# A change to a kernel

A Trainium2 kernel in raw Bass. Each change is traced through the code before it is run; then its result is given, and at the end why.

## The inputs

From the reference program:

~~~python
kernel_name = 'mk_sandwich_d1_jaxref_r8_e53ea6'
~~~

The reference program's inputs, by name, type and shape:

~~~text
L0_attn_x: float32 [8, 1024, 128]
L0_attn_Wq: float32 [1024, 128]
L0_attn_Wk: float32 [1024, 128]
L0_attn_Wv: float32 [2048, 128]
L0_attn_Wb: float32 [16, 128]
L0_attn_Wa: float32 [16, 128]
L0_attn_A_log: float32 [16]
L0_attn_dt_bias: float32 [16]
L0_attn_Wo: float32 [128, 2048]
L0_attn_conv_q: float32 [1024, 4]
L0_attn_conv_k: float32 [1024, 4]
L0_attn_conv_v: float32 [2048, 4]
L0_ffn_W_r: float32 [128, 128]
L0_ffn_W_k: float32 [128, 128]
L0_ffn_W_v: float32 [128, 128]
L0_ffn_mu_r: float32 [128]
L0_ffn_mu_k: float32 [128]
~~~

## The kernel

This version passes the check below. Parts that the changes do not touch are left out, as marked.

~~~python
import numpy as np
import concourse.bass as bass
from concourse import mybir
from contextlib import ExitStack
F32 = mybir.dt.float32
ALU = mybir.AluOpType
ACT = mybir.ActivationFunctionType
P = 128
NB = 8
T = 1024
D = 128
H = 16
# ... lines 13 to 16 left out
NC = T // C
# ... lines 18 to 21 left out
NT = T // P
# ... lines 23 to 27 left out
HALF = ((0, 64), (64, 128))
# ... lines 29 to 32 left out
K_ID, K_LE, K_GT, K_BD, K_ONE, K_MGT, K_MLE, K_XI = 0, 128, 256, 384, 512, 640, 704, 768
# ... lines 34 to 51 left out
        self.sem, self.per = sem, per
# ... lines 53 to 55 left out
def build(nc, x, wtab, wo, wab, hcol, cst, wf, mu, out):
    with ExitStack() as ctx:
        def sb(name, cols, dt=F32):
            return ctx.enter_context(nc.sbuf_tensor(name, [P, cols], dt))
        def sig(name, per=1):
            return Signal(ctx.enter_context(nc.semaphore(name)), per)
# ... lines 62 to 67 left out
        acc5 = accT[:].rearrange("p (j e q d) -> p j e q d", j=NT, e=2, q=4)
# ... lines 69 to 78 left out
        BD = {n: sb(n, NB * P) for n in ("KB", "QG", "PT", "NM", "Z", "X0", "X", "Y", "KT")}
        Vt = sb("Vt", NB * P)
        Rr = sb("Rr", NB * P)
# ... lines 82 to 100 left out
        def bd(n):
            return BD[n][:].rearrange("p (b c) -> p b c", b=NB)
        ps = ctx.enter_context(nc.psum_tensor("ps", [P, 8 * 512], F32))
        def bank(i, n=1):
            return ps[:, i * 512:(i + n) * 512]
        def kc(o, n=P):
            return k_all[:, o:o + n]
        ident = kc(K_ID)
        unit = lambda t, b: t[:, b * P:(b + 1) * P]
# ... lines 110 to 119 left out
        stats = sig("stats")
# ... lines 121 to 132 left out
        xt = [KBuf for KBuf in (BD["KB"], BD["QG"])]
        xn = [BD["PT"], BD["NM"]]
        wab_s = cv[:, 0:64]
        la = Vt
        be = Rr
        tmp = [U, S]
        x_tok = x.rearrange("b (j p) d -> b p j d", p=P)
        pairs = [(b // 2, b % 2) for b in range(NB)]
        with nc.Block() as block:
            @block.sync
            def _(sp):
# ... lines 144 to 148 left out
                for b in range(NB):
                    if b >= 2:
                        sp.wait_ge(x_free.sem, b - 1)
                    sp.dma_start(xt[b % 2][:].rearrange("p (j d) -> p j d", j=NT), x_tok[b]).then_inc(xt_in[b % 2].sem, 16)
            @block.gpsimd
            def _(pool):
# ... lines 155 to 160 left out
                for n in ("Z", "X0", "X", "Y", "KT"):
                    nc.gpsimd.memset(BD[n][:], 0.0).then_inc(bd_zero.sem, 1)
# ... lines 163 to 167 left out
                for n in ("KB", "QG", "PT", "NM"):
                    nc.gpsimd.memset(BD[n][:], 0.0).then_inc(bd_zero.sem, 1)
                pool.wait_ge(bd_zero.sem, len(BD))
            @block.vector
            def _(dve):
                chain = [0]
                def then(ins):
                    chain[0] += 1
                    ins.then_inc(dchain.sem, 1)
                    dve.wait_ge(dchain.sem, chain[0])
                for b in range(NB):
                    src = xt[b % 2][:].rearrange("p (j d) -> p j d", j=NT)
                    dst = xn[b % 2][:].rearrange("p (j d) -> p j d", j=NT)
                    dve.wait_ge(xt_in[b % 2].sem, 16 * (b // 2 + 1))
                    st = small[:, 0:6 * NT].rearrange("p (j k) -> p j k", j=NT)
                    ag = small[:, 64:64 + 2 * NT].rearrange("p (j k) -> p j k", j=NT)
                    for j in range(NT):
                        last = nc.vector.bn_stats(st[:, j, :], src[:, j, :])
                    then(last)
                    for j in range(NT):
                        last = nc.vector.bn_aggr(ag[:, j, :], st[:, j, :])
                    last.then_inc(stats.sem, 1)
                    dve.wait_ge(rstd_s.sem, b + 1)
                    then(nc.vector.reciprocal(small[:, 96:96 + NT], small[:, 88:88 + NT]))
                    if b >= 2:
                        dve.wait_ge(xn_tr.sem, b - 1)
                    for j in range(NT):
                        last = nc.vector.tensor_scalar(dst[:, j, :], src[:, j, :], ag[:, j, 0:1], small[:, 96 + j:97 + j],
                                                       ALU.subtract, ALU.mult)
                        if j == NT - 1:
# ... lines 198 to 201 left out
                raw = bank(0, 4).rearrange("p (n k) -> p n k", k=16)
                for hp in range(HP):
                    nc.vector.tensor_scalar(la[:, hp * P:(hp + 1) * P], raw[:, :, hp], hc[:, hp:hp + 1], None, ALU.add)
# ... lines 205 to 207 left out
                then(nc.vector.tensor_scalar(tmp[0][:], la[:], 0.0, None, ALU.max))
                dve.wait_ge(a_step.sem, 1)
                then(nc.vector.tensor_tensor(tmp[0][:], tmp[0][:], tmp[1][:], ALU.add))
                for hp in range(HP):
                    last = nc.vector.tensor_scalar(la[:, hp * P:(hp + 1) * P], tmp[0][:, hp * P:(hp + 1) * P],
                                                   hc[:, 8 + hp:9 + hp], -1.0, ALU.mult, ALU.mult)
                then(last)
                la4 = la[:].rearrange("p (h c b) -> p h c b", h=HP, c=NC)
                nc.vector.memset(la4[0:1, :, 0, :], RESET)
                then(nc.vector.memset(la4[64:65, :, 0, :], RESET))
                dve.sem_inc(v_step.sem, 1)
                then(nc.vector.tensor_scalar(be[:], be[:], 1.0, None, ALU.add))
                then(nc.vector.reciprocal(tmp[1][:], be[:]))
                then(nc.vector.tensor_scalar(be[:], tmp[1][:], 2.0, None, ALU.mult))
# ... lines 222 to 225 left out
                nc.vector.tensor_scalar(tp[:, :, 8:16], v8(be), -1.0, None, ALU.mult)
                dve.wait_ge(cexp.sem, 1)
                nc.vector.scalar_tensor_tensor(tr[:, :, 0:4], v8(tmp[0])[:, :, 0:4], -1.0, v8(be)[:, :, 0:4], ALU.mult, ALU.mult)
                dve.wait_ge(cexp.sem, 2)
                nc.vector.scalar_tensor_tensor(tr[:, :, 4:8], tr[:, :, 4:8], -1.0, v8(be)[:, :, 4:8], ALU.mult, ALU.mult)
                then(nc.vector.memset(S[:], 0.0))
            @block.scalar
            def _(act):
                act.wait_ge(zeroed.sem, 6)
                for b in range(NB):
                    act.wait_ge(stats.sem, b + 1)
                    ag = small[:, 64:64 + 2 * NT].rearrange("p (j k) -> p j k", j=NT)
                    nc.scalar.activation(small[:, 88:88 + NT], ag[:, :, 1], ACT.Sqrt, bias=eps[:, 0:1]).then_inc(rstd_s.sem, 1)
                    act.wait_ge(xn_tr.sem, b + 1)
                    nc.scalar.activation(xnT3[:, b, HALO:HALO + T], bank(4 + 2 * (b % 2), 2), ACT.Copy).then_inc(xn_ev.sem, 1)
# ... lines 241 to 243 left out
                def then(ins):
                    steps[0] += 1
                    ins.then_inc(rstd_v.sem, 1)
                    act.wait_ge(rstd_v.sem, steps[0])
                then(nc.scalar.activation(tmp[1][:], la[:], ACT.Abs))
                then(nc.scalar.activation(tmp[1][:], tmp[1][:], ACT.Exp, scale=-1.0))
                then(nc.scalar.activation(tmp[1][:], tmp[1][:], ACT.Ln, bias=1.0))
                then(nc.scalar.activation(hc[:, 8:16], hc[:, 8:16], ACT.Exp))
                nc.scalar.activation(be[:], be[:], ACT.Exp, scale=-1.0).then_inc(a_step.sem, 1)
                tp = tabP[:].rearrange("p (n k) -> p n k", k=24)
                tr = tabR[:].rearrange("p (n k) -> p n k", k=16)
                p8 = lambda i: bank(i, 2).rearrange("p (n k) -> p n k", k=8)
                act.wait_ge(cum.sem, 1)
                nc.scalar.activation(tmp[0][:], bank(0, 2), ACT.Exp).then_inc(cexp.sem, 1)
                p4 = lambda i: bank(i).rearrange("p (n k) -> p n k", k=4)
# ... lines 259 to 263 left out
            def _(pe):
                pe.wait_ge(c_in.sem, C_IN)
                for b in range(NB + 1):
                    if b < NB:
# ... lines 268 to 270 left out
                        for j in range(NT):
                            last = nc.tensor.transpose(unit(ps, 16 + 8 * (b % 2) + j), unit(xn[b % 2], j), ident)
                        last.then_inc(xn_tr.sem, 1)
                    if b:
                        pe.wait_ge(xn_ev.sem, b)
                        for c in range(NC):
                            for h in range(2):
                                o = (c * NB + b - 1) * 16
                                last = nc.tensor.matmul(ps[64 * h:64 * h + 64, o:o + 16],
# ... lines 280 to 285 left out
                for k in range(2):
                    nc.tensor.matmul(bank(k), kc(K_LE), la[:, k * 512:(k + 1) * 512], start=True, stop=True)
                    nc.tensor.matmul(bank(4 + k), kc(K_BD), la[:, k * 512:(k + 1) * 512], start=True, stop=True)
                nc.tensor.matmul(bank(2), kc(K_GT), la3[:, :, 0:4], start=True, stop=True)
                for a, z in HALF:
                    up = slice(64 - a, 128 - a)
                    nc.tensor.matmul(bank(3)[up], k_all[a:z, K_GT + a:K_GT + z], la3[a:z, :, 4:8], start=True, stop=True)
                    last = nc.tensor.matmul(bank(6)[up], k_all[a:z, K_LE + a:K_LE + z], la3[a:z, :, 4:8], start=True, stop=True)
# ... lines 294 to 378 left out
        pj = bank(0, 2).rearrange("p (b t) -> p b t", b=NB)
# ... lines 380 to 384 left out
        osq = BD["KB"]
        yt = (half(BD["X"], 1), half(BD["Y"], 1))
# ... lines 387 to 405 left out
        def pair(bk, o=0):
            return bank(bk, 2).rearrange("p (g n) -> p g n", g=2)[:, :, o:o + 4 * C]
        def tiny(bk):
            return bank(bk, 2).rearrange("p (g n) -> p g n", g=2)[:, :, 0:4]
# ... lines 410 to 424 left out
        def pe_dec(pe, n):
            pe.wait_ge(lm_ok.sem, lm_ok.at(n))
            pe.sem_inc(pe_go.sem, 1)
            for i, o in enumerate((K_LE, K_GT)):
                for cls in range(2):
                    for a, z in HALF:
                        c = (PB["dec"] + cls) * 512 + i * 4 * C
                        last = nc.tensor.matmul(ps[place(cls, a), c:c + 4 * C], k_all[a:z, o + a:o + z],
                                                Lm[a:z, i * 512 + cls * 4 * C:i * 512 + (cls + 1) * 4 * C], start=True, stop=True)
            last.then_inc(dec_mm.sem, 1)
        def pe_nk(pe, n):
            pe.wait_ge(sq_k.sem, sq_k.at(n))
            pe.sem_inc(pe_go.sem, 1)
            for i in range(4):
                for cls in range(2):
                    for a, z in HALF:
                        last = nc.tensor.matmul(ps[place(cls, a), (PB["nk"] + cls) * 512 + i:(PB["nk"] + cls) * 512 + i + 1],
# ... lines 442 to 444 left out
        def pe_nq(pe, n):
            pe.wait_ge(sq_q.sem, sq_q.at(n))
            pe.sem_inc(pe_go.sem, 1)
            for i in range(4):
                for h, (a, z) in enumerate(HALF):
                    last = nc.tensor.matmul(ps[:, (PB["nq"] + h) * 512 + i:(PB["nq"] + h) * 512 + i + 1],
                                            sq_qt[a:z, i * P:(i + 1) * P], k_all[a:z, K_BD + a:K_BD + a + 1], start=True, stop=True)
            last.then_inc(nq_mm.sem, 1)
        def pe_gram_k(pe, n):
            pe.wait_ge(silu_k.sem, silu_k.at(n))
            pe.sem_inc(pe_go.sem, 1)
            for i in range(4):
                for cls in range(2):
                    for a, z in HALF:
                        kb = blk64(sl, CLASSES[cls][i], a)
                        last = nc.tensor.matmul(ps[place(cls, a), col64(PB["gk"], cls, i)], kb, kb, start=True, stop=True)
            last.then_inc(gram_k.sem, 1)
        def pe_gram_p(pe, n):
# ... lines 463 to 465 left out
            for i in range(4):
                for cls in range(2):
                    for a, z in HALF:
                        last = nc.tensor.matmul(ps[place(cls, a), col64(PB["gp"], cls, i)], blk64(sl, CLASSES[cls][i], a),
                                                blk64(half(sl, 1), CLASSES[cls][i], a), start=True, stop=True)
            last.then_inc(gram_p.sem, 1)
        def pe_ktr(pe, n):
            pe.wait_ge(silu_k.sem, silu_k.at(n))
            pe.sem_inc(pe_go.sem, 1)
            for i in range(4):
                for cls in range(2):
                    for a, z in HALF:
                        last = nc.tensor.matmul(ps[place(cls, a), col64(PB["ktr"], cls, i)], blk64(sl, CLASSES[cls][i], a),
                                                k_all[a:z, K_ID + a:K_ID + z], start=True, stop=True)
            last.then_inc(k_tr.sem, 1)
        def pe_vtr(pe, m):
            pe.wait_ge(silu_v.sem, silu_v.at(m))
            for b in range(NB):
                last = nc.tensor.transpose(unit(ps, 4 * PB["vtr"] + b), sv[:, b * P:(b + 1) * P], ident)
            last.then_inc(v_tr.sem, 1)
        def pe_y(pe, m, l):
# ... lines 487 to 492 left out
            for i in range(4):
                for cls in range(2):
                    for a, z in HALF:
                        b = CLASSES[cls][i]
                        last = nc.tensor.matmul(ps[place(cls, a), col64(PB["y1" if l else "y0"], cls, i)], blk64(BD["NM"], b, a),
                                                blk64(BD["Z"], b, a), start=True, stop=True)
            last.then_inc(y_mm.sem, 1)
        def pe_x(pe, m):
            pe.wait_ge(z_ok.sem, z_ok.at(m, 1))
            pe.sem_inc(pe_go.sem, 1)
            for i in range(4):
                for cls in range(2):
                    for a, z in HALF:
                        last = nc.tensor.matmul(ps[place(cls, a), col64(PB["x"], cls, i)], blk64(BD["Z"], CLASSES[cls][i], a),
                                                k_all[a:z, K_ID + a:K_ID + z], start=True, stop=True)
            last.then_inc(x_mm.sem, 1)
        def pe_z(pe, m, l):
# ... lines 510 to 515 left out
            for i in range(4):
                for cls in range(2):
                    for a, z in HALF:
                        b = CLASSES[cls][i]
                        q = place(cls, a)
                        last = nc.tensor.matmul(ps[a:z, col64(PB["z1" if l else "z0"], cls, i)],
                                                BD["X" if l else "X0"][q, b * C:(b + 1) * C],
                                                BD["Y"][q, b * C:(b + 1) * C], start=True, stop=True)
            last.then_inc(z_mm.sem, 1)
        def pe_ks(pe, m):
# ... lines 526 to 530 left out
            for i in range(4):
                for cls in range(2):
                    for a, z in HALF:
                        b = CLASSES[cls][i]
                        last = nc.tensor.matmul(ps[place(cls, a), col128(PB["ks"], cls, i)], blk64(sl, b, a), unit(S, b)[a:z],
                                                start=True, stop=True)
            last.then_inc(ks_mm.sem, 1)
        def pe_u(pe, m, g):
# ... lines 539 to 541 left out
            for i in range(4):
                for a, z in HALF:
                    b = CLASSES[g][i]
                    last = nc.tensor.matmul(ps[a:z, col128(PB["u"], g, i)], blk64(BD["Z"], b, a), unit(Rr, b)[a:z],
                                            start=True, stop=True)
            last.then_inc(u_mms[g].sem, 1)
        def o_cols(h, b, d):
            return ps[d:d + 64, (PB["o"] + h) * 512 + b * C:(PB["o"] + h) * 512 + (b + 1) * C]
        def o_part(b, st, cls):
            for h, (a, z) in enumerate(HALF):
                for d in (0, 64):
                    if st:
                        last = nc.tensor.matmul(o_cols(h, b, d), S[a:z, b * P + d:b * P + d + 64], blk64(BD["QG"], b, a),
                                                start=(b == 0), stop=False)
                    else:
                        last = nc.tensor.matmul(o_cols(h ^ cls, b, d), U[a:z, b * P + d:b * P + d + 64], blk64(BD["PT"], b, a),
# ... lines 558 to 579 left out
        def pe_ds(pe, m):
# ... lines 581 to 584 left out
            for i in range(4):
                for cls in range(2):
                    for a, z in HALF:
                        b = CLASSES[cls][i]
                        last = nc.tensor.matmul(ps[place(cls, a), col128(PB["ds"], cls, i)], blk64(BD["KT"], b, a), unit(U, b)[a:z],
                                                start=True, stop=True)
            last.then_inc(ds_mm.sem, 1)
        def pe_ms(pe, m):
            pe.wait_ge(osq_ok.sem, osq_ok.at(m))
            pe.sem_inc(pe_go.sem, 1)
            for h in range(2):
                for i in range(4):
                    last = nc.tensor.matmul(ps[:, (PB["ms"] + h) * 512 + i:(PB["ms"] + h) * 512 + i + 1],
                                            osq[:, h * 512 + i * P:h * 512 + (i + 1) * P], kc(K_ONE, 1), start=True, stop=True)
            last.then_inc(ms_mm.sem, 1)
        def pe_wo(pe, m):
# ... lines 601 to 603 left out
            for h in range(2):
                for i in range(4):
                    last = nc.tensor.matmul(ps[:, col128(PB["wo"], h, i)], oo[:, h * 512 + i * P:h * 512 + (i + 1) * P],
                                            wo_s[:, h * D:(h + 1) * D], start=True, stop=True)
            last.then_inc(wo_mm.sem, 1)
        def act_tap0(act, n, j):
# ... lines 610 to 617 left out
            nc.scalar.activation(cv4[:, j], pj[:, :, 0:C], ACT.Copy, scale=tap(j, 0)).then_inc(tap0[j].sem, 1)
        def act_exp(act, n):
# ... lines 620 to 623 left out
            nc.scalar.activation(ex[:, 0:1024].rearrange("p (i g n) -> p g i n", i=2, g=2),
                                 bank(PB["dec"], 2).rearrange("p (g i n) -> p g i n", g=2, i=2), ACT.Exp).then_inc(dec_ex.sem, 1)
# ... lines 626 to 633 left out
        def act_sq_k(act, n):
# ... lines 635 to 637 left out
            nc.scalar.activation(sq_kt, half(sl, 0), ACT.Square).then_inc(sq_k.sem, 1)
# ... lines 639 to 650 left out
        def act_v(act, m):
# ... lines 652 to 656 left out
            for b in range(NB):
                last = nc.scalar.activation(unit(Vt, b), unit(ps, 4 * PB["vtr"] + b), ACT.Copy, scale=rv[:, b:b + 1])
            last.then_inc(v_ok.sem, 1)
        def act_x(act, m):
# ... lines 661 to 663 left out
            nc.scalar.activation(two(half(BD["X"], 0)), pair(PB["x"]), ACT.Copy).then_inc(x_ok.sem, 1)
        def act_y(act, m, l):
# ... lines 666 to 670 left out
            nc.scalar.activation(two(half(BD["Y"], 0)), pair(PB["y1" if l else "y0"]), ACT.Copy).then_inc(y_ok.sem, 1)
        def act_z1(act, m):
            act.wait_ge(z_mm.sem, z_mm.at(m))
            zp = pair(PB["z1"]).rearrange("p g (b c) -> p g b c", b=4)
            zs = two(half(BD["Z"], 0)).rearrange("p g (b c) -> p g b c", b=4)
# ... lines 676 to 678 left out
        def act_u(act, m, g):
# ... lines 680 to 683 left out
            nc.scalar.activation(half(U, g), bank(PB["u"] + g), ACT.Copy).then_inc(u_oks[g].sem, 1)
        def act_osq(act, m):
# ... lines 686 to 688 left out
            nc.scalar.activation(osq[:], bank(PB["o"], 2), ACT.Square).then_inc(osq_ok.sem, 1)
        def act_oc(act, m):
# ... lines 691 to 693 left out
            nc.scalar.activation(oo[:], bank(PB["o"], 2), ACT.Copy).then_inc(oc_ok.sem, 1)
        def act_yr(act, m):
# ... lines 696 to 699 left out
            for h in range(2):
                for i in range(4):
                    last = nc.scalar.activation(yt[h][:, i * D:(i + 1) * D], ps[:, col128(PB["wo"], h, i)], ACT.Copy,
                                                scale=ro[:, 4 * h + i:4 * h + i + 1])
# ... lines 704 to 709 left out
        def act_rv_exp(act, n):
            act.wait_ge(rv_ln.sem, rv_ln.at(n))
            nc.scalar.activation(rv, rv, ACT.Exp, scale=-0.5).then_inc(rv_ok.sem, 1)
# ... lines 713 to 715 left out
        def act_ro_exp(act, m):
            act.wait_ge(ro_ln.sem, ro_ln.at(m))
            nc.scalar.activation(ro, ro, ACT.Exp, scale=-0.5).then_inc(ro_ok.sem, 1)
# ... lines 719 to 724 left out
        def dve_conv(dve, n, j, lo=1, hi=TAPS):
            for k in range(lo, hi):
# ... lines 727 to 730 left out
                nc.vector.scalar_tensor_tensor(cv4[:, j], pj[:, :, k:k + C], tap(j, k), cv4[:, j],
                                               ALU.mult, ALU.add).then_inc(conv[j].sem, 1)
# ... lines 733 to 738 left out
        def dve_r2(dve, n):
# ... lines 740 to 743 left out
            nc.vector.reciprocal(r2, n2).then_inc(r2_ok.sem, 1)
        def dve_nqs(dve, n):
# ... lines 746 to 748 left out
            nc.vector.tensor_scalar(nqs.rearrange("p (g k) -> p g k", g=2), tiny(PB["nq"]), EPS_L2 * EPS_L2, EPS_RMS,
                                    ALU.max, ALU.mult).then_inc(nqs_ok.sem, 1)
        def dve_ro_in(dve, m):
# ... lines 752 to 755 left out
            nc.vector.tensor_tensor(ro.rearrange("p (g k) -> p g k", g=2), tiny(PB["ms"]),
                                    nqs.rearrange("p (g k) -> p g k", g=2), ALU.add).then_inc(ro_in.sem, 1)
        def dve_n(dve, n):
# ... lines 759 to 763 left out
            nc.vector.tensor_tensor(two(Nd[:]), pair(PB["gk"]), two(exN), ALU.mult).then_inc(nd_ok.sem, 1)
        def dve_p(dve, n):
# ... lines 766 to 769 left out
            nc.vector.tensor_tensor(two(half(BD["PT"], 0)), pair(PB["gp"]), two(exP), ALU.mult).then_inc(pt_ok.sem, 1)
        def dve_k(dve, n):
# ... lines 772 to 774 left out
            nc.vector.tensor_tensor(two(half(BD["KT"], 0)).rearrange("p g (b c) -> p g b c", b=4),
# ... lines 776 to 778 left out
                                    ALU.mult).then_inc(kt_ok.sem, 1)
# ... lines 780 to 784 left out
        def dve_sub(dve, n, lo, hi):
            for k in range(lo, hi):
                if k == 0:
# ... lines 788 to 790 left out
                    ins = nc.vector.tensor_tensor(prod, N16[:, 8:16, 0:8].rearrange("g a (o b) -> g a o b", o=1).to_broadcast([64, 8, 8, 8]),
                                                  X16[:, 0:8, 0:8].rearrange("g (o c) b -> g o c b", o=1).to_broadcast([64, 8, 8, 8]), ALU.mult)
                else:
                    dve.wait_ge(sub.sem, sub.at(n, k))
                if k == 1:
                    ins = nc.vector.tensor_reduce(WT.rearrange("g c a -> g a c"), prod, AX, ALU.add)
                elif k == 2:
                    ins = nc.vector.tensor_tensor(prod, X16[:, 8:16, 8:16].rearrange("g (o b) a -> g a o b", o=1).to_broadcast([64, 8, 8, 8]),
                                                  WT.rearrange("g (o c) b -> g o c b", o=1).to_broadcast([64, 8, 8, 8]), ALU.mult)
                elif k == 3:
                    ins = nc.vector.tensor_reduce(X16[:, 0:8, 8:16].rearrange("g c a -> g a c"), prod, AX, ALU.add)
                ins.then_inc(sub.sem, 1)
        def dve_z0(dve, m):
            dve.wait_ge(z_mm.sem, z_mm.at(m, 1))
            zp = pair(PB["z0"]).rearrange("p g (b c) -> p g b c", b=4)
            zs = two(half(BD["Z"], 0)).rearrange("p g (b c) -> p g b c", b=4)
# ... lines 807 to 810 left out
        def dve_r(dve, m, g):
# ... lines 812 to 816 left out
            for i in range(4):
                b = CLASSES[g][i]
                last = nc.vector.scalar_tensor_tensor(unit(Rr, b), ps[:, col128(PB["ks"], g, i)], cr[:, b:b + 1], unit(Vt, b),
                                                      ALU.mult, ALU.add)
            last.then_inc(r0r1[g].sem, 1)
        def dve_s(dve, m, g):
# ... lines 823 to 825 left out
            nc.vector.tensor_tensor(half(S, g), bank(PB["ds"] + g), half(Sg, g), ALU.add).then_inc(s_oks[g].sem, 1)
        def pool_lm(pool, n):
# ... lines 828 to 830 left out
            for i, o in enumerate((K_MGT, K_MLE)):
                last = nc.gpsimd.tensor_tensor(v3(Lm, i), over(kc(o, C), NB, C),
                                               tabP3[:, bass.ds(n, 1), 0:8].rearrange("p o b -> p b o").to_broadcast([P, NB, C]), ALU.mult)
            last.then_inc(lm_ok.sem, 1)
        def pool_bn(pool, n):
# ... lines 836 to 839 left out
            nc.gpsimd.tensor_tensor(row(bn), tabP3[:, bass.ds(n, 1), 8:16], row(r2), ALU.mult).then_inc(bn_ok.sem, 1)
        def pool_cr(pool, n):
# ... lines 842 to 846 left out
            nc.gpsimd.tensor_tensor(row(cr), tabR3[:, bass.ds(n, 1), 0:8], row(r2), ALU.mult).then_inc(cr_ok.sem, 1)
        def pool_sq_q(pool, n):
# ... lines 849 to 851 left out
            nc.gpsimd.tensor_tensor(sq_qt, half(sl, 1), half(sl, 1), ALU.mult).then_inc(sq_q.sem, 1)
        def pool_dmn(pool, n):
            pool.wait_ge(dec_ex.sem, dec_ex.at(n))
            pool.wait_ge(bn_ok.sem, bn_ok.at(n))
            nc.gpsimd.tensor_tensor(v3(ex, 0), v3(ex, 0), bcast(bn, C), ALU.mult).then_inc(dmn_ok.sem, 1)
        def pool_dmp(pool, n):
            pool.wait_ge(dec_ex.sem, dec_ex.at(n))
            nc.gpsimd.tensor_tensor(v3(ex, 1), v3(ex, 1), over(kc(K_MLE, C), NB, C), ALU.mult).then_inc(dmp_ok.sem, 1)
        def pool_sg(pool, m):
            for g in range(2):
# ... lines 862 to 865 left out
                nc.gpsimd.tensor_tensor(half(Sg, g).rearrange("p (b v) -> p b v", b=4), half(S, g).rearrange("p (b v) -> p b v", b=4),
                                        gam, ALU.mult).then_inc(sg_ok.sem, 1)
        def pool_acc(pool, m, h):
# ... lines 869 to 872 left out
            dst = acc3[:, bass.ds(m % NC, 1), :]
            nc.gpsimd.tensor_tensor(dst, dst, row(yt[h]), ALU.add).then_inc(acc_ok.sem, 1)
        def pool_nm(pool, n):
# ... lines 876 to 878 left out
            nc.gpsimd.tensor_tensor(v3(BD["NM"], 0), v3(Nd, 0), over(kc(K_MGT, C), NB, C), ALU.mult).then_inc(nm_ok.sem, 1)
        def pool_qg(pool, n):
# ... lines 881 to 884 left out
            nc.gpsimd.tensor_tensor(half(BD["QG"], 0), half(sl, 1), half(ex, 2), ALU.mult).then_inc(qg_ok.sem, 1)
# ... lines 886 to 891 left out
        def pool_elim(pool, n):
            pool.wait_ge(n_in.sem, n_in.at(n))
            pool.wait_ge(xi_ok.sem, xi_ok.at(n))
            for k in range(7):
# ... lines 896 to 901 left out
                else:
                    t = tmpE[0:64, 0:2 * r * c].rearrange("g (u j i) -> g u j i", u=2, j=c)
                    nc.gpsimd.tensor_tensor(t, NB8[:, :, c:8, k:c].rearrange("g u i o -> g u o i").to_broadcast([64, 2, c, r]),
                                            XB8[:, :, 0:c, k:c].to_broadcast([64, 2, c, r]), ALU.mult).then_inc(elim.sem, 1)
                    pool.wait_ge(elim.sem, elim.at(n, 2 * k))
                    nc.gpsimd.tensor_tensor(XB8[:, :, 0:c, c:8], XB8[:, :, 0:c, c:8], t, ALU.add).then_inc(elim.sem, 1)
# ... lines 908 to 924 left out
        def sp_g(sp, n):
# ... lines 926 to 928 left out
            for h, (a, z) in enumerate(HALF):
                sp.dma_start(half(ex, 2)[a:z], scrG[bass.ds(n, 1), h, :].to_broadcast([C, NB * C])).then_inc(g_in.sem, 16)
        def sp_gram(sp, n):
# ... lines 932 to 934 left out
            for h, (a, z) in enumerate(HALF):
# ... lines 936 to 952 left out
        def sp_z_in(sp, n):
# ... lines 954 to 957 left out
            for h, (a, z) in enumerate(HALF):
                sp.dma_start(v3(BD["Z"], 0)[a:z], rows(scrZ, h)).then_inc(z_in.sem, 16)
        def sp_x_in(sp, n):
# ... lines 961 to 963 left out
            for h, (a, z) in enumerate(HALF):
                sp.dma_start(v3(BD["X0"], 0)[a:z, 0:4], rows(scrX, h)[:, 0:4]).then_inc(x_in.sem, 16)
                sp.dma_start(v3(BD["X0"], 0)[other(a), 4:8], rows(scrX, h)[:, 4:8]).then_inc(x_in.sem, 16)
        def sp_start(sp):
            for h, n in enumerate(("X", "Y")):
                sp.wait_ge(g_cp.sem, g_cp.at(0, h + 1))
                sp.dma_start(scrG[:, h, :], half(BD[n], 1)).then_inc(g_out.sem, 16)
# ... lines 971 to 1151 left out
                dve_z0(dve, m)
            if n is not None:
                dve_conv(dve, n, 3)
        def pool_body(pool, l, m, n):
            if n is not None:
                pool_lm(pool, n)
            if m is not None:
                pool_qg(pool, m)
                pool_sq_q(pool, m)
            if n is not None:
                pool_bn(pool, n)
                pool_dmn(pool, n)
                pool_dmp(pool, n)
                pool_xi(pool, n)
                pool_cr(pool, n)
            if l is not None:
                pool_acc(pool, l, 0)
            if n is not None:
                pool_elim(pool, n)
                pool_nm(pool, n)
            if m is not None:
                pool_sg(pool, m)
            if l is not None:
                pool_acc(pool, l, 1)
        def program(eng, body):
            body(eng, None, None, 0)
            body(eng, None, 0, 1)
            body(eng, 0, 1, 2)
            with eng.Fori(1, STEPS - 3) as i:
                body(eng, i, i + 1, i + 2)
            body(eng, STEPS - 3, STEPS - 2, STEPS - 1)
            body(eng, STEPS - 2, STEPS - 1, None)
            body(eng, STEPS - 1, None, None)
        with nc.Block() as block:
            @block.sync
            def _(sp):
                sp_start(sp)
                program(sp, sp_body)
            @block.gpsimd
            def _(pool):
                pool.wait_ge(cexp.sem, 2)
                program(pool, pool_body)
            @block.scalar
            def _(act):
                act.preload_act_table_set("silu_and_others")
                act.wait_ge(g_tr.sem, g_tr.at(0))
                for h, n in enumerate(("X", "Y")):
                    nc.scalar.activation(v3(BD[n], 1), bank(4, 2).rearrange("p (b h t) -> p b h t", b=NB, h=2)[:, :, h, :],
                                         ACT.Copy).then_inc(g_cp.sem, 1)
                program(act, act_body)
            @block.vector
            def _(dve):
                program(dve, dve_body)
            @block.tensor
            def _(pe):
                for b in range(NB):
                    last = nc.tensor.transpose(unit(ps, 16 + b), tmp[0][:].rearrange("p (n b) -> p n b", b=NB)[:, :, b], ident)
                last.then_inc(g_tr.sem, 1)
                pe.wait_ge(g_cp.sem, g_cp.at(0))
                program(pe, pe_body)
        f_w = sig("f_w")
        f_zc = sig("f_zc")
        f_x = [sig("f_x0"), sig("f_x1")]
        f_out = [sig("f_out0"), sig("f_out1")]
        f_tr = sig("f_tr")
        f_st = [sig("f_st0"), sig("f_st1"), sig("f_st2")]
        f_sd = [sig("f_sd0"), sig("f_sd1"), sig("f_sd2")]
        f_nb = sig("f_nb")
        f_n0 = sig("f_n0")
        f_r1 = sig("f_r1")
        f_n1 = sig("f_n1")
        f_t1 = sig("f_t1")
        f_ev = sig("f_ev")
        f_wm = sig("f_wm")
        f_k = sig("f_k")
        f_rl = sig("f_rl")
        f_ka = sig("f_ka")
        f_r = sig("f_r")
        f_sg = sig("f_sg")
        f_v = sig("f_v")
# ... lines 1232 to 1240 stand in the diff
        wf_s = sq[:, 0:3 * P]
        wm = [sq[:, 384 + k * P:384 + (k + 1) * P] for k in range(4)]
        out_tok = out.rearrange("b (j p) d -> b p j d", p=P)
        t3 = lambda t: t[:].rearrange("p (j d) -> p j d", j=NT)
        st = [small[:, 48 * k:48 * k + 6 * NT].rearrange("p (j k) -> p j k", j=NT) for k in range(3)]
        ag = [small[:, 144 + 16 * k:160 + 16 * k].rearrange("p (j k) -> p j k", j=NT) for k in range(3)]
        sd = [small[:, 192 + 8 * k:200 + 8 * k] for k in range(3)]
        rs = [small[:, 216 + 8 * k:224 + 8 * k] for k in range(3)]
        nb = small[:, 240:248]
        mu1 = small[:, 248:250]
        with nc.Block() as block:
            @block.sync
            def _(sp):
# ... lines 1254 to 1279 stand in the diff
                def then(ins):
                    chain[0] += 1
                    ins.then_inc(f_ch.sem, 1)
                    dve.wait_ge(f_ch.sem, chain[0])
                def stats(src, k):
                    for j in range(NT):
                        last = nc.vector.bn_stats(st[k][:, j, :], src[:, j, :])
                    then(last)
# ... lines 1288 to 1389 stand in the diff
                                                        start=(q == 0), stop=(q == 1))
                        last.then_inc(f_k.sem, 1)
                        for j in range(NT):
                            for q in range(2):
# ... lines 1394 to 1410 stand in the diff
    import concourse.bacc as bacc
    from concourse.bass_utils import run_bass_kernel_spmd
    f = lambda a: np.asarray(a)
    wk = f(L0_attn_Wk).reshape(HP, P, D)
    wq = f(L0_attn_Wq).reshape(HP, P, D)
    wv = f(L0_attn_Wv).reshape(HP, 2, P, D)
    w = np.stack([wk, wq, wv[:, 0], wv[:, 1]], 1)
    w = w.transpose(3, 0, 1, 2).reshape(D, HP, 2, 2 * P)
    ck = f(L0_attn_conv_k).reshape(HP, P, TAPS)
    cq = f(L0_attn_conv_q).reshape(HP, P, TAPS)
    cvw = f(L0_attn_conv_v).reshape(HP, 2, P, TAPS)
    taps = np.stack([ck, cq, cvw[:, 0], cvw[:, 1]], 1).transpose(2, 0, 1, 3).reshape(P, HP, 2, 2 * TAPS)
    wtab = np.concatenate([w, taps], 3)
    wo = f(L0_attn_Wo).reshape(D, HP, 2, DV).transpose(3, 1, 2, 0).reshape(DV, HP, 2 * D)
    wa = f(L0_attn_Wa).reshape(HP, 2, D).transpose(2, 1, 0)
    wb = f(L0_attn_Wb).reshape(HP, 2, D).transpose(2, 1, 0)
    wab = np.concatenate([np.concatenate([wa, wb], 2).reshape(D, 32), np.concatenate([wa, wb[:, ::-1]], 2).reshape(D, 32)], 1)
    col = lambda a: np.repeat(f(a).reshape(HP, 2).T, C, axis=0)
    hcol = np.concatenate([col(L0_attn_dt_bias), col(L0_attn_A_log)], 1)
    wf = np.concatenate([f(L0_ffn_W_r).T, f(L0_ffn_W_k).T, f(L0_ffn_W_v).T], 1)
    mu = np.stack([f(L0_ffn_mu_r), f(L0_ffn_mu_k)], 1)
    arrays = {"x": f(L0_attn_x), "wtab": wtab, "wo": wo, "wab": wab, "hcol": hcol, "cst": constants(), "wf": wf, "mu": mu}
    arrays = {k: np.ascontiguousarray(v) for k, v in arrays.items()}
    nc = bacc.Bacc("TRN2", target_bir_lowering=False, num_devices=1)
    args = [nc.dram_tensor(k, v.shape, mybir.dt.from_np(v.dtype), kind="ExternalInput").ap() for k, v in arrays.items()]
    out = nc.dram_tensor("out", (NB, T, D), F32, kind="ExternalOutput").ap()
    build(nc, *args, out)
    r = run_bass_kernel_spmd(nc, [arrays], core_ids=[0])
    return r.results[0]["out"]
~~~

## The check

Each version is built for the chip and then run in the instruction-level simulator with its race detector on. The run must end, and the outputs must be finite and agree with the reference within bounds. A version can fail by a data race, a semaphore race, a deadlock, NaN or inf, wrong values, a read of memory that it has not written, or a refusal by the build. The simulator fills memory that was never written with NaN and refuses most reads of bytes that still belong to an earlier tile.

## Change 1, to the kernel above

~~~diff
--- before.py
+++ after.py
@@ -1232,9 +1232,10 @@
         f_rg = sig("f_rg")
         f_n2 = sig("f_n2")
         f_y = sig("f_y")
+        f_r2 = sig("f_r2")
         f_ch = sig("f_ch")
         x_s = (BD["KB"], BD["QG"])
-        x1 = (BD["PT"], BD["NM"], BD["X0"])
+        x1 = (BD["PT"], BD["NM"], BD["X0"], Rr)
         yo = (BD["Z"], BD["X"])
         n1, ka, sg, rg = BD["Y"], U, S, oo
         hx = cv[:, 0:1 + T]
@@ -1254,26 +1255,35 @@
                 sp.dma_start(wf_s, wf).then_inc(f_w.sem, 16)
                 for b in range(2):
                     sp.dma_start(t3(x_s[b]), x_tok[b]).then_inc(f_x[b].sem, 16)
-                for b in range(NB):
-                    if b + 2 < NB:
-                        sp.wait_ge(f_r1.sem, b + 1)
-                        sp.dma_start(t3(x_s[b % 2]), x_tok[b + 2]).then_inc(f_x[b % 2].sem, 16)
-                    sp.wait_ge(f_y.sem, b + 1)
-                    sp.dma_start(out_tok[b], t3(yo[b % 2])).then_inc(f_out[b % 2].sem, 16)
+                for b in range(2, NB + 3):
+                    if b < NB:
+                        sp.wait_ge(f_r1.sem, b - 1)
+                        sp.dma_start(t3(x_s[b % 2]), x_tok[b]).then_inc(f_x[b % 2].sem, 16)
+                    if b >= 3:
+                        sp.wait_ge(f_y.sem, b - 2)
+                        sp.dma_start(out_tok[b - 3], t3(yo[(b - 3) % 2])).then_inc(f_out[(b - 3) % 2].sem, 16)
                 for k in range(2):
                     sp.wait_ge(f_out[k].sem, 16 * (NB // 2))
             @block.gpsimd
             def _(pool):
                 nc.gpsimd.memset(hx[:, 0:1], 0.0).then_inc(f_zc.sem, 1)
-                for i in range(NB + 2):
-                    if i < NB:
-                        pool.wait_ge(f_n0.sem, i + 1)
-                        pool.wait_ge(f_x[i % 2].sem, 16 * (i // 2 + 1))
-                        nc.gpsimd.tensor_tensor(x1[i % 3][:], x1[i % 3][:], x_s[i % 2][:], ALU.add).then_inc(f_r1.sem, 1)
-                    if i >= 2:
-                        b = i - 2
+                for i in range(-2, NB + 1):
+                    if i + 2 < NB:
+                        b = i + 2
+                        pool.wait_ge(f_n0.sem, b + 1)
+                        pool.wait_ge(f_x[b % 2].sem, 16 * (b // 2 + 1))
+                        nc.gpsimd.tensor_tensor(x1[b % 4][:], x1[b % 4][:], x_s[b % 2][:], ALU.add).then_inc(f_r1.sem, 1)
+                    if i >= 1:
+                        b = i - 1
+                        pool.wait_ge(f_r2.sem, b + 1)
+                        if b >= 2:
+                            pool.wait_ge(f_out[b % 2].sem, 16 * (b // 2))
+                        for j in range(NT):
+                            last = nc.gpsimd.tensor_scalar(t3(yo[b % 2])[:, j, :], t3(rg)[:, j, :], ag[2][:, j, 0:1], rs[2][:, j:j + 1],
+                                                           ALU.subtract, ALU.mult)
+                        last.then_inc(f_n2.sem, 1)
                         pool.wait_ge(f_n2.sem, b + 1)
-                        nc.gpsimd.tensor_tensor(yo[b % 2][:], yo[b % 2][:], x1[b % 3][:], ALU.add).then_inc(f_y.sem, 1)
+                        nc.gpsimd.tensor_tensor(yo[b % 2][:], yo[b % 2][:], x1[b % 4][:], ALU.add).then_inc(f_y.sem, 1)
             @block.vector
             def _(dve):
                 chain = [0]
@@ -1288,102 +1298,108 @@
                     for j in range(NT):
                         last = nc.vector.bn_aggr(ag[k][:, j, :], st[k][:, j, :])
                     last.then_inc(f_st[k].sem, 1)
-                def norm(src, dst, k, done):
-                    for j in range(NT):
-                        last = nc.vector.tensor_scalar(dst[:, j, :], src[:, j, :], ag[k][:, j, 0:1], rs[k][:, j:j + 1],
-                                                       ALU.subtract, ALU.mult)
-                    last.then_inc(done.sem, 1)
                 dve.wait_ge(f_w.sem, 16)
                 then(nc.vector.tensor_scalar(mu1, muc[:], -1.0, 1.0, ALU.mult, ALU.add))
                 for k in range(2):
                     nc.vector.tensor_scalar(wm[2 * k], wf_s[:, k * P:(k + 1) * P], muc[:, k:k + 1], None, ALU.mult)
                     last = nc.vector.tensor_scalar(wm[2 * k + 1], wf_s[:, k * P:(k + 1) * P], mu1[:, k:k + 1], None, ALU.mult)
                 last.then_inc(f_wm.sem, 1)
-                for i in range(NB + 2):
-                    b = i - 1
-                    if i < NB:
-                        dve.wait_ge(f_tr.sem, i + 1)
+                for i in range(-2, NB + 1):
+                    if 0 <= i + 1 < NB:
+                        b = i + 1
+                        dve.wait_ge(f_r1.sem, b + 1)
+                        stats(t3(x1[b % 4]), 1)
+                    if i + 2 < NB:
+                        b = i + 2
+                        dve.wait_ge(f_tr.sem, b + 1)
                         stats(bank(0, 2).rearrange("p (j d) -> p j d", j=NT), 0)
-                        dve.wait_ge(f_sd[0].sem, i + 1)
+                        dve.wait_ge(f_sd[0].sem, b + 1)
                         then(nc.vector.reciprocal(rs[0], sd[0]))
                         nc.vector.scalar_tensor_tensor(nb, ag[0][:, :, 0], -1.0, rs[0], ALU.mult, ALU.mult).then_inc(f_nb.sem, 1)
-                    if i >= 2:
-                        dve.wait_ge(f_sd[2].sem, i - 1)
-                        then(nc.vector.reciprocal(rs[2], sd[2]))
-                        if i >= 4:
-                            dve.wait_ge(f_out[i % 2].sem, 16 * (i // 2 - 1))
-                        norm(t3(rg), t3(yo[i % 2]), 2, f_n2)
-                        dve.wait_ge(f_n2.sem, i - 1)
-                    if 0 < i <= NB:
-                        dve.wait_ge(f_v.sem, b + 1)
-                        dve.wait_ge(f_sg.sem, b + 1)
+                    if 0 <= i + 1 < NB:
+                        b = i + 1
+                        dve.wait_ge(f_sd[1].sem, b + 1)
+                        then(nc.vector.reciprocal(rs[1], sd[1]))
+                        if b:
+                            dve.wait_ge(f_t1.sem, b)
+                        for j in range(NT):
+                            last = nc.vector.tensor_scalar(t3(n1)[:, j, :], t3(x1[b % 4])[:, j, :], ag[1][:, j, 0:1], rs[1][:, j:j + 1],
+                                                           ALU.subtract, ALU.mult)
+                        last.then_inc(f_n1.sem, 1)
+                    if i >= 1:
+                        dve.wait_ge(f_sd[2].sem, i)
+                        nc.vector.reciprocal(rs[2], sd[2]).then_inc(f_r2.sem, 1)
+                    if 0 <= i < NB:
+                        dve.wait_ge(f_v.sem, i + 1)
+                        dve.wait_ge(f_sg.sem, i + 1)
+                        if i:
+                            dve.wait_ge(f_n2.sem, i)
                         nc.vector.tensor_tensor(rg[:], bank(4, 2), sg[:], ALU.mult).then_inc(f_rg.sem, 1)
-                        dve.wait_ge(f_rg.sem, b + 1)
+                        dve.wait_ge(f_rg.sem, i + 1)
                         stats(t3(rg), 2)
-                    if i < NB:
-                        dve.wait_ge(f_r1.sem, i + 1)
-                        stats(t3(x1[i % 3]), 1)
-                        dve.wait_ge(f_sd[1].sem, i + 1)
-                        then(nc.vector.reciprocal(rs[1], sd[1]))
-                        if i:
-                            dve.wait_ge(f_t1.sem, i)
-                        norm(t3(x1[i % 3]), t3(n1), 1, f_n1)
             @block.scalar
             def _(act):
                 def root(b, k):
                     act.wait_ge(f_st[k].sem, b + 1)
                     nc.scalar.activation(sd[k], ag[k][:, :, 1], ACT.Sqrt, bias=eps[:, 0:1]).then_inc(f_sd[k].sem, 1)
-                for i in range(NB + 1):
-                    b = i - 1
-                    if i < NB:
-                        root(i, 0)
-                    if i < NB:
-                        act.wait_ge(f_nb.sem, i + 1)
-                        if i >= 3:
-                            act.wait_ge(f_y.sem, i - 2)
-                        for j in range(NT):
-                            last = nc.scalar.activation(t3(x1[i % 3])[:, j, :], unit(ps, j), ACT.Identity,
-                                                        bias=nb[:, j:j + 1], scale=rs[0][:, j:j + 1])
-                        last.then_inc(f_n0.sem, 1)
-                    if i:
-                        act.wait_ge(f_k.sem, b + 1)
-                        if b:
-                            act.wait_ge(f_v.sem, b)
-                        nc.scalar.activation(ka[:], bank(4, 2), ACT.Relu).then_inc(f_rl.sem, 1)
-                        act.wait_ge(f_rl.sem, b + 1)
-                        nc.scalar.activation(ka[:], ka[:], ACT.Square).then_inc(f_ka.sem, 1)
-                        act.wait_ge(f_r.sem, b + 1)
-                        if b:
-                            act.wait_ge(f_rg.sem, b)
-                        nc.scalar.activation(sg[:], bank(6, 2), ACT.Sigmoid).then_inc(f_sg.sem, 1)
-                        root(b, 2)
-                    if i < NB:
-                        root(i, 1)
+                for i in range(-2, NB):
+                    if 0 <= i + 1 < NB:
+                        root(i + 1, 1)
+                    if i >= 0:
                         act.wait_ge(f_t1.sem, i + 1)
                         if i:
                             act.wait_ge(f_k.sem, i)
                             act.wait_ge(f_r.sem, i)
                         nc.scalar.activation(hx[:, 1:1 + T], bank(2, 2), ACT.Copy).then_inc(f_ev.sem, 1)
+                    if i + 2 < NB:
+                        b = i + 2
+                        root(b, 0)
+                        act.wait_ge(f_nb.sem, b + 1)
+                        if b >= 4:
+                            act.wait_ge(f_y.sem, b - 3)
+                        for j in range(NT):
+                            last = nc.scalar.activation(t3(x1[b % 4])[:, j, :], unit(ps, j), ACT.Identity,
+                                                        bias=nb[:, j:j + 1], scale=rs[0][:, j:j + 1])
+                        last.then_inc(f_n0.sem, 1)
+                    if i >= 0:
+                        act.wait_ge(f_k.sem, i + 1)
+                        if i:
+                            act.wait_ge(f_v.sem, i)
+                        nc.scalar.activation(ka[:], bank(4, 2), ACT.Relu).then_inc(f_rl.sem, 1)
+                        act.wait_ge(f_rl.sem, i + 1)
+                        nc.scalar.activation(ka[:], ka[:], ACT.Square).then_inc(f_ka.sem, 1)
+                        act.wait_ge(f_r.sem, i + 1)
+                        if i:
+                            act.wait_ge(f_rg.sem, i)
+                        nc.scalar.activation(sg[:], bank(6, 2), ACT.Sigmoid).then_inc(f_sg.sem, 1)
+                        root(i, 2)
             @block.tensor
             def _(pe):
                 pe.wait_ge(f_wm.sem, 1)
                 pe.wait_ge(f_zc.sem, 1)
-                for i in range(NB + 1):
-                    b = i - 1
-                    if i < NB:
+                for i in range(-2, NB):
+                    if i >= 0:
+                        pe.wait_ge(f_n1.sem, i + 1)
                         if i:
-                            pe.wait_ge(f_n0.sem, i)
-                        a, z = HALF[i % 2]
+                            pe.wait_ge(f_ev.sem, i)
+                        for j in range(NT):
+                            last = nc.tensor.transpose(unit(ps, 8 + j), unit(n1, j), ident)
+                        last.then_inc(f_t1.sem, 1)
+                    if i + 2 < NB:
+                        b = i + 2
+                        if b:
+                            pe.wait_ge(f_n0.sem, b)
+                        a, z = HALF[b % 2]
                         for g in range(2):
                             for e in range(2):
                                 last = nc.tensor.matmul(bank(g)[64 * e:64 * e + 64], k_all[a:z, K_ID + a:K_ID + z],
-                                                        acc5[a:z, 4 * g:4 * g + 4, e, i // 2, :], start=True, stop=True)
+                                                        acc5[a:z, 4 * g:4 * g + 4, e, b // 2, :], start=True, stop=True)
                         last.then_inc(f_tr.sem, 1)
-                    if i:
-                        pe.wait_ge(f_ev.sem, b + 1)
-                        if b:
-                            pe.wait_ge(f_rg.sem, b)
-                            pe.wait_ge(f_sg.sem, b)
+                    if i >= 0:
+                        pe.wait_ge(f_ev.sem, i + 1)
+                        if i:
+                            pe.wait_ge(f_rg.sem, i)
+                            pe.wait_ge(f_sg.sem, i)
                         for k in range(2):
                             for q in range(2):
                                 last = nc.tensor.matmul(bank(4 + k), wm[2 + q], hx[:, 1 - q + k * 512:1 - q + (k + 1) * 512],
@@ -1394,17 +1410,10 @@
                                 last = nc.tensor.matmul(unit(ps, 24 + j), hx[:, 1 - q + j * P:1 - q + (j + 1) * P], wm[q],
                                                         start=(q == 0), stop=(q == 1))
                         last.then_inc(f_r.sem, 1)
-                        pe.wait_ge(f_ka.sem, b + 1)
+                        pe.wait_ge(f_ka.sem, i + 1)
                         for j in range(NT):
                             last = nc.tensor.matmul(unit(ps, 16 + j), unit(ka, j), wf_s[:, 2 * P:3 * P], start=True, stop=True)
                         last.then_inc(f_v.sem, 1)
-                    if i < NB:
-                        pe.wait_ge(f_n1.sem, i + 1)
-                        if i:
-                            pe.wait_ge(f_ev.sem, i)
-                        for j in range(NT):
-                            last = nc.tensor.transpose(unit(ps, 8 + j), unit(n1, j), ident)
-                        last.then_inc(f_t1.sem, 1)
 def kernel(L0_attn_x, L0_attn_Wq, L0_attn_Wk, L0_attn_Wv, L0_attn_Wb, L0_attn_Wa, L0_attn_A_log, L0_attn_dt_bias,
            L0_attn_Wo, L0_attn_conv_q, L0_attn_conv_k, L0_attn_conv_v, L0_ffn_W_r, L0_ffn_W_k, L0_ffn_W_v,
            L0_ffn_mu_r, L0_ffn_mu_k):
~~~

### Trace

1. The hunks, in diff order.
 - Names: a new semaphore `f_r2`; `x1` grows from three tiles to four, the fourth being `Rr`.
 - SP: one loop `range(2, NB + 3)` that loads x for b and stores output b-3.
 - Pool: loop -2..8. It adds x for batch i+2, then does the third normalization of batch i-1 from `rg`, `ag[2]` and `rs[2]` into `yo`, incrementing `f_n2`, then the final add.
 - DVE: `norm` is removed. Loop -2..8 has stats 1 for i+1, stats 0 for i+2, norm 1 for i+1, the reciprocal for i-1 with `f_r2`, and `rg` for i.
 - ACT: loop -2..7 has root 1, the `hx` eviction, root 0 with the x1 write, then relu, square, sigmoid and root 2.
 - PE: loop -2..7 has transposes to banks 2-3, acc matmuls to banks 0-1, then k/r/v matmuls to banks 4-7.

2. Does `Rr` suit as an x1 tile? It is allocated as `sb("Rr", NB * P)`: 1024 fp32 columns, the same width as `BD["PT"]`. Its earlier users, `be` and `dve_r`/`pe_u`, belong to earlier Blocks. The printed tail names no other view of it. ACT writes all eight j slices before `f_n0`, so Pool's in-place add reads written bytes. No SBUF is added.

3. x1 reuse. For b=4 ACT waits `f_y >= b - 3` = 1, meaning y(0) is finished and slot 0 is free. For b=7 it waits for 4, which is y(3), slot 3. DVE's norm 1 read of the same slot happened at iteration b-5, before the `f_r2` increment that y(b-4) needed. Every reader of the slot is covered.

4. Prologue by hand.
 - i=-2: PE writes banks 0-1 for batch 0 and `f_tr`=1. DVE does stats 0, ACT root(0,0), DVE `nb`, ACT x1[0] and `f_n0`=1, Pool `f_r1`=1.
 - i=-1: PE waits `f_n0` 1 and `f_tr` becomes 2. DVE waits `f_r1` 1, does stats 1(0), then stats 0(1). ACT does root(0,1), root(1,0), x1[1]. DVE then does norm 1(0) and `f_n1`=1.
 The order of the roots on ACT, 1 then 0, matches the order of the stats on DVE.

5. Trip i=0. PE transposes batch 0 on `f_n1` 1 and gives `f_t1`=1; ACT evicts and gives `f_ev`=1. PE next waits `f_n0` 2 and gives `f_tr`=3, so DVE can finish stats 0(2). ACT writes x1[2]. DVE waits `f_t1` 1 and writes n1(1). PE does k and r; ACT does relu, square, sigmoid; PE does v. DVE waits `f_v` and `f_sg`, writes `rg`, and `f_st[2]`=1 releases root(0,2). No engine waits on a later item of its own chain.

6. Can i=1 close a cycle through Pool? DVE needs `f_n2 >= 1` before `rg`. Pool i=1 first needs `f_n0` 4, from ACT before its relu, and x(3). SP at b=3 loads x(3) after `f_r1 >= 2`, before waiting for `f_y` 1. Pool then waits `f_r2 >= 1`, which DVE incremented ahead of its `f_n2` wait. It closes.

7. Middle trip i=5. ACT's x1(7) waits `f_y` 4, made by Pool at i=4. Pool's r1(7) waits `f_x[1]` 64. SP at b=7 loads it after `f_r1 >= 6`, and SP at b=6 was held by `f_y >= 4`, already met at Pool i=4. Pool's y(4) waits `f_out[0]` 32: stores 0 and 2 went out at SP b=3 and 5. No cycle.

8. Last trips. DVE i=7 gives `f_r2`=7, Pool i=7 makes n2(6) with `f_n2`=7, DVE writes rg(7). ACT i=7 ends with root(7,2) and `f_sd[2]`=8. DVE i=8 gives `f_r2`=8, Pool i=8 gives `f_y`=8, SP b=10 stores 7. Each `f_out` reaches 64, the final wait. Every batch is covered once.

9. Are `rg`, `ag[2]` and `rs[2]` safe while Pool reads them? `rg` and the following stats wait `f_n2 >= i`, so n2(i-1) has finished. The reciprocal for batch i-1 is issued before this iteration's `f_n2` wait, which looks exposed. At i=2 it overwrites rs[2] of batch 0; iteration 1 already waited `f_n2 >= 1`, which is n2(0). At i=8 iteration 7 waited for 7, which is n2(6). The WAR hazard is ordered. ACT overwrites `sd[2]` only after `f_st[2]` reaches i+1, behind that reciprocal on DVE.

10. Does Pool see its inputs? `f_r2` comes after `f_sd[2]`, ACT's root waited `f_st[2]`, and DVE had waited `f_rg` before the stats. So `rg`, `ag[2]` and `rs[2]` are all ordered. Inside Pool, the eight slices are followed by `pool.wait_ge(f_n2.sem, b + 1)` before the add. GPSIMD Engine Reference in the Trainium skill warns that cores do not wait for each other without the semaphore; this wait is present, and each core works on its own partitions anyway. All operands are SBUF, so the ban on Pool touching PSUM is respected.

11. Statistics with index 0 and 1. DVE rewrites `rs[0]`/`nb` after `f_sd[0]` b+1, and ACT issues that root after the x1(b-1) activations; its queue is strict FIFO. `f_tr` b+1 also depended on `f_n0` b. `ag[1]` is rewritten after ACT's read was confirmed by `f_sd[1]`, and after norm 1, which DVE's wait in the `then` behind `bn_stats` covers. The `then` around `reciprocal(rs[1])` keeps the scalar read fresh. `n1` is rewritten only after `f_t1 >= b`.

12. PSUM. Banks 0-1 wait `f_n0`, and DVE's stats precede that through `f_nb`. Banks 2-3 wait `f_ev >= i`. Banks 4-7 wait `f_rg >= i` and `f_sg >= i`; v overwrites 4-5 after `f_ka`, behind relu. `hx` waits `f_k` and `f_r`; `ka` waits `f_v`; `sg` waits `f_rg`. No bank has two engines at once.

13. Semaphores. `f_n2` moves to Pool alone and `f_r2` to DVE alone. Loads of one parity are separated by `f_r1`, stores by the `f_out` wait before `yo` is rewritten. The total number of semaphores cannot be formed from the printed lines, and one more is small growth.

14. Weighing. The arithmetic per batch is unchanged. The riskiest new access is Pool's read of `rs[2]` beside DVE's next reciprocal; the previous iteration's `dve.wait_ge(f_n2.sem, i)` closes it. No fault was found, so the forecast is a pass.

Verdict before the run: it passes the check (chance of passing: 88 in 100).

### Result

The version passed the check. It also gave the right result on a Trainium2 chip.

## Why change 1 passed

A near version deadlocked:

~~~text
DeadlockException: Deadlock detected!
simulate(): machine quiescent with 31 timeline(s) still parked — deadlock:
  core 0 I-4581: parked on SemWait { wait: SyncWait { sync_type: semaphore, id: 237, ant_name: Some("f_y"), wait_mode: sem_ge_imm, wait_value: Some(1), wait_reg: None }, receive_overhead_ns: 0 }
  core 0 I-4622: parked on SemWait { wait: SyncWait { sync_type: semaphore, id: 212, ant_name: Some("f_x1"), wait_mode: sem_ge_imm, wait_value: Some(32), wait_reg: None }, receive_overhead_ns: 35 }
[cut]
~~~

From that version to this one:

~~~diff
--- before.py
+++ after.py
@@ -1256,12 +1256,11 @@
                 for b in range(2):
                     sp.dma_start(t3(x_s[b]), x_tok[b]).then_inc(f_x[b].sem, 16)
-                for b in range(2, NB):
-                    sp.wait_ge(f_r1.sem, b - 1)
-                    sp.dma_start(t3(x_s[b % 2]), x_tok[b]).then_inc(f_x[b % 2].sem, 16)
-                    sp.wait_ge(f_y.sem, b - 1)
-                    sp.dma_start(out_tok[b - 2], t3(yo[b % 2])).then_inc(f_out[b % 2].sem, 16)
-                for b in range(NB - 2, NB):
-                    sp.wait_ge(f_y.sem, b + 1)
-                    sp.dma_start(out_tok[b], t3(yo[b % 2])).then_inc(f_out[b % 2].sem, 16)
+                for b in range(2, NB + 3):
+                    if b < NB:
+                        sp.wait_ge(f_r1.sem, b - 1)
+                        sp.dma_start(t3(x_s[b % 2]), x_tok[b]).then_inc(f_x[b % 2].sem, 16)
+                    if b >= 3:
+                        sp.wait_ge(f_y.sem, b - 2)
+                        sp.dma_start(out_tok[b - 3], t3(yo[(b - 3) % 2])).then_inc(f_out[(b - 3) % 2].sem, 16)
                 for k in range(2):
                     sp.wait_ge(f_out[k].sem, 16 * (NB // 2))
~~~

The place where this could most easily have broken is the order of loads and stores on SP. On Pool, iteration i does the x1 add of batch i+2 before y of batch i-1. At i=1 it therefore waits for x(3), `f_x[1]` at `16 * (3 // 2 + 1)` = 32, before it can raise `f_y` to 1.

The near version, at b=2, loaded x(2) and then ran `sp.wait_ge(f_y.sem, b - 1)`, a wait for 1. The load of x(3) stood behind it, at b=3. The message shows both ends: I-4581 parked on `f_y` 1 and I-4622 on `f_x1` 32. That these are SP and Pool follows from the code, since the message does not name engines.

The passing version guards the store with `if b >= 3:` and waits `b - 2`. At b=3 the load of x(3) needs only `f_r1` 2 and goes out before the wait for `f_y` 1. In general x(b) is behind a wait for `f_y` b-3, that is y(b-4), while Pool needs x(b) just before y(b-3).

The kernel before the change ran Pool's y(i-2) after the add of batch i, and SP loaded x(b+2) before waiting for y(b), so it had no cycle. The deciding rule is in-order waiting in the code's two streams.

The trace in hindsight. The forecast was right. Step 6 decided it: it found that Pool at i=1 needs x(3) before y(0), and that SP loads x(3) "before waiting for `f_y` 1". Step 7 repeats the count for batch 7: SP at b=6 waits for `f_y` 4, which Pool made at i=4, so the load at b=7 can go out. The pass in the simulator and the right result on the chip agree with step 9's closing of the `rs[2]` overwrite and with step 10's Pool operands. They also show that the semaphores fit, which step 13 left open because lines are left out; the total itself stays unknown. Step 2 partly rests on left-out lines for other uses of `Rr`.

To carry over. When a software pipeline is deepened, compare the load that the consumer needs before it can raise a semaphore with the loads that the DMA queue issues before it waits on that semaphore. Run the first steady trip by hand on both streams.
